# A change to a kernel

A Trainium2 kernel in raw Bass. Each change is traced through the code before it is run; then its result is given, and at the end why.

## The inputs

From the reference program:

~~~python
kernel_name = 'mk_adj_preln_d1_adj_r2_cb8bfc'
_drawn_inputs = setup_inputs
def setup_inputs(seed: int=0):
    np.random.seed(seed)
    _w = jnp.asarray
    def _rec_inputs():
        import jax
        import jax.numpy as jnp
        _gk = jax.random.key(seed)
        x = -0.0002928 + 1 * jax.random.normal(jax.random.fold_in(_gk, 1), (4096, 256), jnp.float32)
        _a = jax.random.bernoulli(jax.random.fold_in(_gk, 2), 0.000976562, (4096, 4096))
        adj = _a.astype(jnp.int32)
        return (x, adj)
    x, adj = _rec_inputs()
    def _L0_gnn_setup():
        import jax, jax.numpy as jnp
        import numpy as np
        N_X, N_NEIGH, D_IN, D_HID, D_OUT = (4096, 4096, 256, 32, 128)
        NEG_BIG = -9000000000000000.0
        key = jax.random.key(seed)
        ks = jax.random.split(key, 16)
        s_in = 1.0 / np.sqrt(D_IN)
        s_hid = 1.0 / np.sqrt(D_HID)
        return {'x': jax.random.normal(ks[0], (N_X, D_IN), jnp.float32), 'neigh': jax.random.normal(ks[1], (N_NEIGH, D_IN), jnp.float32), 'adj': jax.random.randint(ks[2], (N_X, N_NEIGH), 0, 2, jnp.int32), 'Wx1': jax.random.uniform(ks[3], (D_IN, D_HID), jnp.float32, -s_in, s_in), 'bx1': jnp.zeros((D_HID,), jnp.float32), 'Wx2': jax.random.uniform(ks[4], (D_HID, D_HID), jnp.float32, -s_hid, s_hid), 'bx2': jnp.zeros((D_HID,), jnp.float32), 'Wn1': jax.random.uniform(ks[5], (D_IN, D_HID), jnp.float32, -s_in, s_in), 'bn1': jnp.zeros((D_HID,), jnp.float32), 'Wn2': jax.random.uniform(ks[6], (D_HID, D_HID), jnp.float32, -s_hid, s_hid), 'bn2': jnp.zeros((D_HID,), jnp.float32), 'Wv': jax.random.uniform(ks[7], (D_IN, D_OUT), jnp.float32, -s_in, s_in), 'bv': jnp.zeros((D_OUT,), jnp.float32), 'Wfx': jax.random.uniform(ks[8], (D_IN, D_OUT), jnp.float32, -s_in, s_in), 'bfx': jnp.zeros((D_OUT,), jnp.float32)}
    _L0_gnn_all = _L0_gnn_setup()
    _L0_gnn_in = {k: v for k, v in _L0_gnn_all.items() if k in ('neigh', 'Wx1', 'bx1', 'Wx2', 'bx2', 'Wn1', 'bn1', 'Wn2', 'bn2', 'Wv', 'bv', 'Wfx', 'bfx')}
    del _L0_gnn_all
    return {'x': x, 'adj': adj, 'L0_gnn_neigh': _L0_gnn_in['neigh'], 'L0_gnn_Wx1': _L0_gnn_in['Wx1'], 'L0_gnn_bx1': _L0_gnn_in['bx1'], 'L0_gnn_Wx2': _L0_gnn_in['Wx2'], 'L0_gnn_bx2': _L0_gnn_in['bx2'], 'L0_gnn_Wn1': _L0_gnn_in['Wn1'], 'L0_gnn_bn1': _L0_gnn_in['bn1'], 'L0_gnn_Wn2': _L0_gnn_in['Wn2'], 'L0_gnn_bn2': _L0_gnn_in['bn2'], 'L0_gnn_Wv': _L0_gnn_in['Wv'], 'L0_gnn_bv': _L0_gnn_in['bv'], 'L0_gnn_Wfx': _L0_gnn_in['Wfx'], 'L0_gnn_bfx': _L0_gnn_in['bfx']}
def setup_inputs(seed=0):
    import zlib
    import numpy as np
    out = dict(_drawn_inputs(seed))
    spreads = {'L0_gnn_bx1': (0.0, 2.0),
     'L0_gnn_bx2': (0.0, 0.585),
     'L0_gnn_bn1': (0.0, 2.0),
     'L0_gnn_bn2': (0.0, 2.0),
     'L0_gnn_bv': (0.0, 0.1),
     'L0_gnn_bfx': (0.0, 0.1)}
    factors = {'L0_gnn_Wx1': 8.0, 'L0_gnn_Wx2': 8.0, 'L0_gnn_Wn1': 8.0, 'L0_gnn_Wn2': 8.0}
    for name, (base, spread) in spreads.items():
        noise = np.random.default_rng([zlib.crc32(name.encode()), seed]).standard_normal(out[name].shape)
        drawn = base * np.exp(spread * noise) if base else spread * noise
        out[name] = jnp.asarray(drawn.astype(out[name].dtype))
    for name, factor in factors.items():
        out[name] = (out[name] * factor).astype(out[name].dtype)
    return out
~~~

## The kernel

This version passes the check below. Parts that the changes do not touch are left out, as marked.

~~~python
import concourse.bass as bass
from concourse import mybir
from contextlib import ExitStack
def preln_gnn(nc, x, adj, neighT, wide, hidden, out):
    f32, bf16, f16, i32, u32 = (mybir.dt.float32, mybir.dt.bfloat16, mybir.dt.float16, mybir.dt.int32,
                                mybir.dt.uint32)
    ALU = mybir.AluOpType
    ACT = mybir.ActivationFunctionType
    AX = mybir.AxisListType
    P = 128
    N, D = x.shape
    M = adj.shape[1]
    KD = D // P
    R = 4
    G = N // (P * R)
    NT = N // P
    GW = P * R
    H = hidden.shape[0]
    DO = D // 2
    TW = DO + H
    MC = M // P
    Q = M // 512
    BIG = float(2 ** 100)
    EPS = 1e-5
    CELL = 512
    NK = M // CELL
    SEG = 4
    NC = SEG * 8
    NCAND = 3 * NC
    RANKS = 16
    J = 3
    X = RANKS - J
    CH = 2
    E = R * CH
    EXPBITS = 0x7F800000
    ROWBASE = (127 + 9) * 512
    NONE = 8192
    PKX, PKS, PKR, PKQ = 0, X, X + 1, X + 2
    PKW = X + 2 + H
# ... lines 40 to 43 left out
    PARTS = [[(0, R // 2), (R // 2, R)]] * G
    ROOTS = [(0, 1), (1, 3), (3, 5), (5, 7), (7, 8)]
    ROOTS_BY = [next(n for n, (g0, g1) in enumerate(ROOTS) if g0 <= g < g1) + 1 for g in range(G)]
    PARTS_BY = [sum(len(PARTS[i]) for i in range(g + 1)) for g in range(G)]
    ctx = ExitStack()
    with ctx:
        def sb(name, shape, dt=f32):
            return ctx.enter_context(nc.sbuf_tensor(name, shape, dt))
        def sem(name):
            return ctx.enter_context(nc.semaphore(name))
        table = nc.dram_tensor("table", (M + 1, TW), f32).ap()
# ... lines 55 to 59 left out
        before = sb("before", [P, P], bf16)
# ... lines 61 to 98 left out
        NA = 3
        NB = 3
# ... lines 101 to 137 left out
        NCB = 3
# ... lines 139 to 141 left out
        prod = wide_all[:, 0:R * J * H].rearrange("p (r j h) -> p r j h", r=R, j=J)
        prodx = sb("prodx", [P, E, H])
        rawscore = sb("rawscore", [P, R, J])
# ... lines 145 to 158 left out
        flag = sb("flag", [1, 1], i32)
        spare = colsall[:].rearrange("p b r j w -> p (b r j w)")
        d_adjt = [adjt[b][:] for b in range(2)]
        L = adjt[2][:].bitcast(f32)
        naT = bitsall[:, 1:NB, :].rearrange("p b m -> p (b m)").bitcast(f32)[0:H + 1, :]
        masked = bits[0]
        V = spare[:, 0:MC * DO].rearrange("p (c d) -> p c d", d=DO)
        na = spare[:, MC * DO:MC * TW].rearrange("p (c h) -> p c h", h=H)
        negpart = [spare[:, MC * TW + 512 * k:MC * TW + 512 * (k + 1)] for k in range(2)]
        PT = [spare[:, MC * TW + 512 * (2 + k):MC * TW + 512 * (3 + k)] for k in range(2)]
        d_q = hgrp[:].rearrange("p r d -> p (r d)")[:, 0:R * (H + 1)].rearrange("p (r h) -> p r h", r=R)
        xag = rowsT[0][0:H + 1, 0, :]
        TAIL = MC * TW + 512 * 4
# ... lines 172 to 178 left out
        psS = [ctx.enter_context(nc.psum_tensor(f"psS{b}", [P, 512], f32)) for b in range(2)]
        psT2 = ctx.enter_context(nc.psum_tensor("psT2", [P, 1024], f32))
        psT = [psT2[:, 512 * k:512 * (k + 1)] for k in range(KD)]
        psW = ctx.enter_context(nc.psum_tensor("psW", [P, 1024], f32))
        psE = ctx.enter_context(nc.psum_tensor("psE", [P, 512], f32))
        psO = ctx.enter_context(nc.psum_tensor("psO", [P, 512], f32))
# ... lines 185 to 195 left out
        psCheck = psE[:, 380:381]
# ... lines 197 to 200 left out
        NNW, NXW = 1, 3
# ... lines 202 to 249 left out
        start_made = sem("start_made")
        start_copied = sem("start_copied")
        ends_ready = sem("ends_ready")
        passed_ready = sem("passed_ready")
        pick_ready = sem("pick_ready")
        picked = sem("picked")
        got_ready = sem("got_ready")
        slot_ready = sem("slot_ready")
        slotx_ready = sem("slotx_ready")
        xsum_ready = sem("xsum_ready")
        xindex_ready = sem("xindex_ready")
        pickT_ready = sem("pickT_ready")
        away_from = sem("away_from")
        gathered = [sem(f"gathered{b}") for b in range(NCB)]
        xgathered = [sem(f"xgathered{b}") for b in range(NCB)]
        prod_ready = sem("prod_ready")
        prodx_ready = sem("prodx_ready")
        raw_ready = sem("raw_ready")
        xscore_ready = sem("xscore_ready")
        spread_ready = sem("spread_ready")
        spread_made = sem("spread_made")
        score_ready = sem("score_ready")
        leak_ready = sem("leak_ready")
        masked_ready = sem("masked_ready")
        smax_ready = sem("smax_ready")
        shifted = sem("shifted")
        exp_ready = sem("exp_ready")
        zsum_ready = sem("zsum_ready")
        zinv_ready = sem("zinv_ready")
        pnorm_ready = sem("pnorm_ready")
        back_made = sem("back_made")
# ... lines 281 to 287 left out
        check_step = sem("check_step")
        check_sum = sem("check_sum")
        flag_ready = sem("flag_ready")
        d_table = sem("d_table")
        d_naT = sem("d_naT")
# ... lines 293 to 312 left out
        NPC = 11
        def tiles(g):
            return slice(R * g, R * (g + 1))
        def groups(g0, g1):
            return slice(R * g0, R * g1)
        def exists(g):
            return 0 <= g < G
        block = ctx.enter_context(nc.Block())
        @block.sync
        def _(sp):
            def load_adj(t):
                if t >= NA:
                    sp.wait_ge(adj_read, t - NA + 1)
                sp.dma_start(adjt[t % NA][:], adj_v[t // R, :, t % R, :]).then_inc(adj_loaded[t % NA], 16)
            def load_x(g):
                sp.dma_start(xall[:, tiles(g), :], x_v[g]).then_inc(x_loaded[g], 16)
# ... lines 329 to 331 left out
            def store(g):
                sp.wait_ge(result_ready, g + 1)
                sp.dma_start(out_v[g], xall[:, tiles(g), :]).then_inc(out_stored, 16)
# ... lines 335 to 342 left out
            for t in range(NA + 1, NT):
# ... lines 344 to 346 left out
                if t % R == 1 and t >= 2 * R and t // R + 3 < G:
                    load_x(t // R + 3)
                if t >= 17 and t % R == 1:
                    store((t - 17) // R)
            for g in range(R, G):
                store(g)
            sp.wait_ge(flag_ready, 1)
            incomplete = sp.value_load(flag[0:1, 0:1], min_val=0, max_val=1)
            with sp.If(incomplete != 0):
                sp.dma_start(V, tab_r[:, :, 0:DO]).then_inc(d_table, 16)
# ... lines 357 to 359 left out
                def dense_loads(g, last):
                    sp.wait_ge(d_right, R * g + 1)
                    sp.dma_start(xres, x_v[g, :, :, DO:D]).then_inc(d_xres, 16)
                    for r in range(2, R):
                        sp.wait_ge(d_mask, R * g + r - 1)
                        sp.dma_start(d_adjt[r % 2], adj_v[g, :, r, :]).then_inc(d_adj[r % 2], 16)
                    for r in range(0 if last else 2):
                        sp.wait_ge(d_mask, R * g + r + 3)
                        sp.dma_start(d_adjt[r], adj_v[g + 1, :, r, :]).then_inc(d_adj[r], 16)
# ... lines 369 to 373 left out
        def _(pool):
            nfilled = [0]
            def fill(t, v):
                nc.gpsimd.memset(t, v).then_inc(filled, 1)
                nfilled[0] += 1
            def select(m, op, fill_, base, mult=1, step=-1, n=P):
                pool.wait_ge(filled, nfilled[0])
                nc.gpsimd.affine_select(out=m, in_=m, compare_op=op, fill=fill_, base=base,
                                        pattern=[[step, n]], channel_multiplier=mult).then_inc(filled, 1)
                nfilled[0] += 1
            def count_up(t, n, base, mult=0, step=1):
                nc.gpsimd.iota(t, pattern=[[step, n]], base=base, channel_multiplier=mult,
                               allow_small_or_imprecise_dtypes=True).then_inc(consts_ready, 1)
            def add_values(j):
                pool.wait_ge(tab_ready, j + 1)
                pool.wait_ge(vsum_added, j)
                nc.gpsimd.tensor_tensor(vsum, vsum, tab[j][:, :, 0:DO], ALU.add).then_inc(vsum_added, 1)
            def roots(n):
                g0, g1 = ROOTS[n]
                ts = groups(g0, g1)
                pool.wait_ge(var_ready, R * g1)
                nc.gpsimd.tensor_scalar(vareps[:, ts], meanvar[:, ts, 1], EPS, None, ALU.add).then_inc(vareps_ready, 1)
                pool.wait_ge(vareps_ready, n + 1)
                nc.gpsimd.tensor_tensor(rstd[:, ts], vareps[:, ts], halfneg[:, 0:R * (g1 - g0)], ALU.pow).then_inc(rstd_ready, 1)
            def gather(g):
                b = g % NCB
                def own(r):
                    for j in range(J):
                        nc.gpsimd.indirect_dma_start(cols[b][:, r, j, :], None, table[:, :],
                                                     bass.IndirectOffsetOnAxis(ap=index[g % 2][:, r, j:j + 1], axis=0),
                                                     bounds_check=bound, oob_is_err=False).then_inc(gathered[b], 16)
                def others():
                    pool.wait_ge(xindex_ready, g + 1)
                    for e in range(E):
                        nc.gpsimd.indirect_dma_start(cols[b][:, e // CH, J + e % CH, :], None, table[:, :],
                                                     bass.IndirectOffsetOnAxis(ap=xindex[:, e:e + 1], axis=0),
                                                     bounds_check=bound, oob_is_err=False).then_inc(xgathered[b], 16)
                if g >= NCB:
                    pool.wait_ge(mixed, g - NCB + 1)
                for i, (r0, r1) in enumerate(PARTS[g]):
                    if i == 1 and g in (0, 1, 3, 5):
                        roots((0, 1, 3, 5).index(g) + 1)
                    pool.wait_ge(index_ready, PARTS_BY[g] - len(PARTS[g]) + i + 1)
                    for r in range(r0, r1):
                        if r == 2 and g == G - 1:
                            others()
                        own(r)
                if g < G - 1:
                    others()
            fill(ident[:], 0.0)
            select(ident[:], ALU.not_equal, 1.0, 0)
            fill(vsum, 0.0)
            fill(identb[:], 0.0)
            fill(before[:], 1.0)
            fill(nowhere[:], float(2 ** 20))
            fill(unused[:], -BIG)
            select(identb[:], ALU.not_equal, 1.0, 0)
            select(before[:], ALU.is_ge, 0.0, -1, -1, 1)
            count_up(colcode[:], CELL, 0)
            count_up(colno[:], CH * P, 0)
            count_up(rowno[:], P, 1)
            count_up(colid[:], 1, 0, 1)
            nc.gpsimd.iota(negslot[:], pattern=[[P, CH], [-1, X]], base=0, channel_multiplier=0,
                           allow_small_or_imprecise_dtypes=True).then_inc(consts_ready, 1)
            pool.wait_ge(filled, nfilled[0])
            nc.gpsimd.memset(nowhere[:, 0:1], float(M + 257)).then_inc(consts_ready, 1)
            nc.gpsimd.memset(unused[:, 0:1], 0.0).then_inc(consts_ready, 1)
# ... lines 441 to 446 left out
            for j in range(G):
                add_values(j)
                if j == 5:
                    roots(0)
            pool.wait_ge(vmean_copied, 1)
            nc.gpsimd.dma_start(table[M:M + 1, :], vmean[:]).then_inc(mean_stored, 16)
            for j in range(G):
                pool.wait_ge(table_stored[j], 16)
            pool.wait_ge(mean_stored, 16)
            pool.wait_ge(consts_ready, NPC + 1)
            pool.wait_ge(wide_made, G)
            bound = pool.to_reg(M)
            for g in range(G):
                gather(g)
        @block.tensor
        def _(pe):
            def turn_x(g):
                pe.wait_ge(h_ready, R * (g + 1))
                if g == 0:
                    pe.wait_ge(filled, 2)
                    pe.wait_ge(tab_ready, G)
                if g > 0:
                    pe.wait_ge(T_copied, g)
                    pe.wait_ge(txT_copied, g)
                    pe.wait_ge(q_ready, g)
                for k in range(KD):
                    for r in range(R):
                        last = nc.tensor.transpose(psT[k][:, r * P:(r + 1) * P], hgrp[:, r, k * P:(k + 1) * P], ident[:])
                last.then_inc(turned, 1)
            def wide_n(j):
                pe.wait_ge(n_loaded[j], 16)
                if j >= 2:
                    pe.wait_ge(tab_ready, j - 1)
                for r in range(R):
                    for k in range(KD):
                        o = 512 * (r // 2) + TW * (r % 2)
                        last = nc.tensor.matmul(psN[j % 2][:, o:o + TW], staged[:, j, k, r * P:(r + 1) * P],
                                                wide_w["n"][:, k, :], start=k == 0, stop=k == KD - 1)
                last.then_inc(wide_made, 1)
            def wide_x(g):
                pe.wait_ge(T_copied, g + 1)
                if g == 0:
                    pe.wait_ge(tab_ready, G)
                    pe.wait_ge(bias_ready, 10)
                else:
                    pe.wait_ge(tanh_x, g)
                for r in range(R):
                    o = 512 * (r // 2) + TW * (r % 2)
                    if r % 2 == 0:
                        nc.tensor.matmul(psW[:, o:o + 2 * TW], onesb[:], bias_rows[:].rearrange("p b w -> p (b w)"),
                                         start=True, stop=False)
                    for k in range(KD):
                        last = nc.tensor.matmul(psW[:, o:o + TW], rowsT[g % 2][:, k, r * P:(r + 1) * P],
                                                wide_w["x"][:, k, :], start=False, stop=r % 2 == 1 and k == KD - 1)
                last.then_inc(wide_made, 1)
            def turn_tx(g):
                pe.wait_ge(tanh_x, g + 1)
                nc.tensor.transpose(psTx, tx[:], ident[:]).then_inc(tx_turned, 1)
            def make_q(g):
                pe.wait_ge(txT_copied, g + 1)
                nc.tensor.matmul(psQ, onesrow, qb[:].rearrange("p r h -> p (r h)"), start=True, stop=False)
                nc.tensor.matmul(psQ, txT[:], qw[:].rearrange("p r h -> p (r h)"), start=False,
                                 stop=True).then_inc(q_made, 1)
            def prepare():
                nc.tensor.matmul(psPrep, w2xT, w2nT, start=True, stop=True).then_inc(qw_made, 1)
            def prepare_bias():
                pe.wait_ge(qw_ready, 1 + R)
                nc.tensor.matmul(psPrep[0:1, :], b2x, w2nT, start=True, stop=True).then_inc(qw_made, 1)
            def search(t):
                b, c = t % 2, t % NB
                pe.wait_ge(adj_read, t + 1)
                if t >= 2:
                    pe.wait_ge(cells_kept, SEG * (t - 1))
                nc.tensor.matmul(psS[b][:], ones16[:], colcode[:], start=True, stop=False)
                for k in range(NK):
                    last = nc.tensor.matmul(psS[b][:], bitdiag[:, k, :], bits[c][:, k * CELL:(k + 1) * CELL],
                                            start=False, stop=k == NK - 1)
                last.then_inc(searched, 1)
            def place_extra(g):
                pe.wait_ge(extra_ready, PARTS_BY[g])
                if g > 0:
                    pe.wait_ge(got_ready, g)
                else:
                    pe.wait_ge(vmean_copied, 1)
                    pe.wait_ge(qw_ready, 2 + R)
                nc.tensor.matmul(psStart, before[:], extra[:], start=True, stop=True).then_inc(start_made, 1)
            def pick_extra(g):
                pe.wait_ge(pick_ready, R * (g + 1))
                pe.wait_ge(start_copied, g + 1)
                pe.wait_ge(ends_ready, g + 1)
                pe.wait_ge(pkx_ready, PARTS_BY[g])
                pe.wait_ge(q_ready, g + 1)
                for e in range(E):
                    r, c = e // CH, e % CH
                    last = nc.tensor.matmul(psPick[:, e, :], pick[g % 2][:, r, c * P:(c + 1) * P], pk[:, R * g + r, 0:PKW],
                                            start=True, stop=True)
                last.then_inc(picked, 1)
            def spread_scores(g):
                pe.wait_ge(spread_ready, g + 1)
                pe.wait_ge(pickT_ready, g + 1)
                if g > 0:
                    pe.wait_ge(result_ready, g)
                for e in range(E):
                    last = nc.tensor.matmul(psSpread[:, e // CH, :], pickT[g % 2][:, e, :], spread[:, e, :],
                                            start=e % CH == 0, stop=e % CH == CH - 1)
                last.then_inc(spread_made, 1)
            def give_back(g):
                pe.wait_ge(pnorm_ready, g + 1)
                for e in range(E):
                    r, c = e // CH, e % CH
                    last = nc.tensor.matmul(psBack[:, e, :], pick[g % 2][:, r, c * P:(c + 1) * P], pnorm[:, r, J:RANKS],
                                            start=True, stop=True)
                last.then_inc(back_made, 1)
            def mix(g):
                b = g % NCB
                pe.wait_ge(xweighted, g + 1)
                pe.wait_ge(backx_ready, g + 1)
                for e in range(E):
                    r, c = e // CH, e % CH
                    last = nc.tensor.matmul(psMix[:, r, :], pickT[g % 2][:, e, :], cols[b][:, r, J + c, 0:DO],
                                            start=c == 0, stop=c == CH - 1)
                last.then_inc(mixed, 1)
            def check():
                pe.wait_ge(check_step, 6)
                nc.tensor.matmul(psCheck, onesf[:], badsum[:], start=True, stop=True).then_inc(check_sum, 1)
            def keep_warm(n):
                pe.wait_ge(cells_kept, SEG * NT)
                for k in range(n):
                    nc.tensor.matmul(psS[0][:], bitdiag[:, k % NK, :], bits[(NT - 1) % NB][:, 0:CELL], start=True, stop=True)
# ... lines 576 to 587 left out
            last.then_inc(mean_made, 1)
            prepare_bias()
            turn_x(0)
            search(1)
            wide_x(0)
            search(2)
            turn_tx(0)
            make_q(0)
            search(3)
            place_extra(0)
            search(R)
            pick_extra(0)
            turn_x(1)
            for i in range(-1, G):
                f = i + 2
                if i >= 0 and exists(i + 1):
                    place_extra(i + 1)
                if exists(f):
                    search(R * f + 1)
                if i >= 0 and exists(i + 1):
                    pick_extra(i + 1)
                if exists(i):
                    spread_scores(i)
                if i == G - 1:
                    check()
                    keep_warm(10)
                    pe.wait_ge(prod_ready, G)
                    keep_warm(8)
                if exists(f):
                    search(R * f + 2)
                    wide_x(f)
                if exists(i):
                    give_back(i)
                if i == G - 1:
                    keep_warm(6)
                if exists(f):
                    search(R * f + 3)
                if exists(i):
                    mix(i)
                if exists(f):
                    turn_tx(f)
                    make_q(f)
                if exists(f + 1):
                    search(R * (f + 1))
                    turn_x(f + 1)
            pe.wait_ge(flag_ready, 1)
            incomplete = pe.value_load(flag[0:1, 0:1], min_val=0, max_val=1)
            with pe.If(incomplete != 0):
                pe.wait_ge(result_ready, G)
# ... lines 637 to 644 left out
                with pe.Fori(0, G) as g:
                    pe.wait_ge(d_qcopied, g + 1)
                    pe.sem_inc(pe_gate, 1)
                    for r in range(R):
                        last = nc.tensor.transpose(dbank[5][0:H + 1, r * P:(r + 1) * P], d_q[:, r, :], ident[:])
                    last.then_inc(d_qturned, 1)
                    pe.wait_ge(d_xag, g + 1)
                    for r in range(R):
# ... lines 653 to 659 left out
                        def weights_T(u):
                            pe.wait_ge(d_pt[u % 2], (Q // 2) * t + u // 2 + 1)
                            for c in range(4):
                                last = nc.tensor.transpose(dbank[2 + u % 2][:, c * P:(c + 1) * P],
                                                           L[:, (4 * u + c) * P:(4 * u + c + 1) * P], ident[:])
                            last.then_inc(d_xpose, 1)
# ... lines 666 to 668 left out
                        for u in range(Q):
# ... lines 670 to 672 left out
                            for c in range(4):
                                last = nc.tensor.matmul(dbank[4][:, 0:DO], PT[u % 2][:, c * P:(c + 1) * P], V[:, 4 * u + c, :],
                                                        start=(u == 0 and c == 0), stop=(u == Q - 1 and c == 3))
                        last.then_inc(d_agg, 1)
        @block.scalar
        def _(act):
# ... lines 679 to 683 left out
            def read_adj(t):
                act.wait_ge(adj_loaded[t % NA], 16 * (t // NA + 1))
                if t >= NB:
                    act.wait_ge(searched, t - NB + 1)
                if t == NB - 1:
                    act.wait_ge(vsum_added, 6)
                    for j in range(3, 6):
                        act.wait_ge(table_stored[j], 16)
                nc.scalar.activation(bits[t % NB], adjt[t % NA][:], ACT.Relu,
                                     accum_out=adjsum[:, t:t + 1]).then_inc(adj_read, 1)
            def copy_T(g):
                act.wait_ge(turned, g + 1)
                if g >= 2:
                    act.wait_ge(wide_made, G + g - 1)
                else:
                    act.wait_ge(vsum_added, g + 2)
                    act.wait_ge(table_stored[g + 1], 16)
                nc.scalar.activation(rowsT[g % 2][:].rearrange("p k w -> p (k w)"), psT2[:], ACT.Copy).then_inc(T_copied, 1)
            def tanh_rows(j):
                act.wait_ge(tab_ready, j + 1)
                nc.scalar.activation(tab[j][:, :, DO:TW], tab[j][:, :, DO:TW], ACT.Tanh).then_inc(tanh_n, 1)
                act.wait_ge(tanh_n, j + 1)
                act.dma_start(tab_w[j], tab[j]).then_inc(table_stored[j], 16)
            def normalise(g):
                act.wait_ge(shift_ready, g + 1)
                act.wait_ge(x_loaded[g], 16)
                if g > 0:
                    act.wait_ge(turned, g)
                else:
                    act.wait_ge(vsum_added, 1)
                    act.wait_ge(table_stored[0], 16)
                for r in range(R):
                    t = R * g + r
                    nc.scalar.activation(hgrp[:, r, :], xall[:, t, :], ACT.Relu, scale=rstd[:, t:t + 1],
                                         bias=shift[:, t:t + 1]).then_inc(h_ready, 1)
            def tanh_hid(g):
                act.wait_ge(left_ready, g + 1)
                if g > 0:
                    act.wait_ge(tx_turned, g)
                nc.scalar.activation(tx[:].rearrange("p (a c h) -> p a c h", a=2, c=2), psW_v[:, :, :, DO:TW],
                                     ACT.Tanh).then_inc(tanh_x, 1)
            def copy_txT(g):
                act.wait_ge(tx_turned, g + 1)
                if g > 0:
                    act.wait_ge(q_made, g)
                nc.scalar.activation(txT[:], psTx, ACT.Copy).then_inc(txT_copied, 1)
            def keep_picked(g):
                act.wait_ge(picked, g + 1)
                if g >= 2:
                    act.wait_ge(prodx_ready, g - 1)
                nc.scalar.activation(got[g % 2][:], psPick, ACT.Copy).then_inc(got_ready, 1)
            def extra_rows(g):
                b = g % 2
                act.wait_ge(got_ready, g + 1)
                if g >= 2:
                    act.wait_ge(mixed, g - 1)
                if g == 1:
                    for j in (6, 7):
                        act.wait_ge(table_stored[j], 16)
                for e in range(E):
                    nc.scalar.activation(pickT[b][:, e, :], rowno[:], ACT.Square, bias=got[b][:, e, PKR:PKR + 1]).then_inc(away_from, 1)
                act.wait_ge(away_from, E * (g + 1))
                nc.scalar.activation(pickT[b], pickT[b], ACT.Relu, bias=1.0, scale=-1.0).then_inc(pickT_ready, 1)
            def exponentials(g):
                act.wait_ge(shifted, g + 1)
                nc.scalar.activation(prob[:], masked_s[:], ACT.Exp).then_inc(exp_ready, 1)
# ... lines 750 to 764 left out
            for i in range(-1, G):
# ... lines 766 to 783 left out
                if exists(f + 1):
                    read_adj(R * (f + 1) + 1)
            act.wait_ge(flag_ready, 1)
            incomplete = act.value_load(flag[0:1, 0:1], min_val=0, max_val=1)
            with act.If(incomplete != 0):
# ... lines 789 to 814 left out
        def _(dve):
            def table_rows(j):
                dve.wait_ge(wide_made, j + 1)
                if j == 0:
                    dve.wait_ge(n_weights_loaded, 16 * NNW)
                nc.vector.tensor_tensor(tab[j].rearrange("p (a c) w -> p a c w", a=2), psN_v[j % 2],
                                        bias_n.unsqueeze(1).unsqueeze(1).to_broadcast([P, 2, 2, TW]),
                                        ALU.add).then_inc(tab_ready, 1)
            def moments(g):
                dve.wait_ge(x_loaded[g], 16)
                if g > 0:
                    dve.wait_ge(var_ready, R * g)
                for r in range(R):
                    nc.vector.bn_stats(stats[:, r, :], xall[:, R * g + r, :]).then_inc(stats_ready, 1)
                dve.wait_ge(stats_ready, R * (g + 1))
                for r in range(R):
                    nc.vector.bn_aggr(meanvar[:, R * g + r, :], stats[:, r, :]).then_inc(var_ready, 1)
            def shifts(g):
                dve.wait_ge(rstd_ready, ROOTS_BY[g])
                dve.wait_ge(var_ready, R * (g + 1))
                nc.vector.scalar_tensor_tensor(shift[:, tiles(g)], meanvar[:, tiles(g), 0], -1.0, rstd[:, tiles(g)],
                                               ALU.mult, ALU.mult).then_inc(shift_ready, 1)
            def left_half(g):
                dve.wait_ge(wide_made, G + g + 1)
                dve.wait_ge(h_ready, R * (g + 1))
                xl = xall[:, tiles(g), 0:DO].rearrange("p (a c) w -> p a c w", a=2)
                nc.vector.tensor_tensor(xl, psW_v[:, :, :, 0:DO], xl, ALU.add).then_inc(left_ready, 1)
            def keep_q(g):
                dve.wait_ge(q_made, g + 1)
                nc.vector.tensor_copy(pk[:, tiles(g), PKQ:PKW + 1], psQ.rearrange("p (r h) -> p r h", r=R)).then_inc(q_ready, 1)
            def cells(t):
                g, r = t // R, t % R
                dve.wait_ge(searched, t + 1)
                if g > 0 and r == 0:
                    dve.wait_ge(replaced, R * g)
                for s in range(SEG):
                    w = CELL // SEG
                    nc.vector.max(cand[:, r, 8 * s:8 * s + 8], psS[t % 2][:, s * w:(s + 1) * w]).then_inc(cells_kept, 1)
            def rank(g, part):
# ... lines 854 to 859 left out
                for k in range(2):
                    have = cand[:, r0:r1, k * NC:(k + 1) * NC]
                    if k:
                        dve.wait_ge(rest_ready, 2 * q + k)
                    nc.vector.tensor_scalar(topbits[:, r0:r1], have.bitcast(i32), EXPBITS, None, ALU.bitwise_and).then_inc(bits_split, 1)
                    dve.wait_ge(bits_split, 2 * q + k + 1)
                    nc.vector.tensor_tensor(cand[:, r0:r1, (k + 1) * NC:(k + 2) * NC], have, topbits[:, r0:r1].bitcast(f32),
# ... lines 867 to 876 left out
            def decode(g, part):
# ... lines 878 to 884 left out
                if q > 0:
                    dve.wait_ge(pkx_ready, q)
                nc.vector.tensor_scalar(codebits[:, rs], cb, EXPBITS, None, ALU.bitwise_and).then_inc(code_split, 1)
                nc.vector.tensor_scalar(codeband[:, rs], cb, 23, 9, ALU.logical_shift_right, ALU.logical_shift_left).then_inc(code_split, 1)
                nc.vector.tensor_scalar(taken[:, rs], cd, float(CELL), None, ALU.is_ge).then_inc(taken_ready, 1)
                dve.wait_ge(code_split, 3 * q + 1)
                nc.vector.tensor_tensor(codelow[:, rs], cd, codebits[:, rs].bitcast(f32), ALU.subtract).then_inc(code_split, 1)
# ... lines 892 to 895 left out
                dve.wait_ge(code_split, 3 * q + 3)
                nc.vector.tensor_scalar(coden[:, rs], codelow[:, rs], CELL - 1, None, ALU.bitwise_and).then_inc(coden_ready, 1)
                dve.wait_ge(taken_ready, q + 1)
                nc.vector.tensor_reduce(count[:, ts], taken[:, rs], AX.X, ALU.add).then_inc(counted, 1)
                dve.wait_ge(coden_ready, q + 1)
                nc.vector.scalar_tensor_tensor(place[:, rs], codeband[:, rs], float(-ROWBASE), coden[:, rs], ALU.add, ALU.add).then_inc(place_ready, 1)
                dve.wait_ge(counted, q + 1)
                nc.vector.tensor_scalar(extra[:, rs], count[:, ts], float(-J), 0.0, ALU.add, ALU.max).then_inc(extra_ready, 1)
                dve.wait_ge(place_ready, q + 1)
                dve.wait_ge(away_ready, q + 1)
                nc.vector.tensor_tensor(index[b][:, rs], place[:, rs], away[:, rs], ALU.add).then_inc(index_ready, 1)
                nc.vector.tensor_scalar(pk[:, ts, PKX:PKX + X], place[:, rs, J:RANKS], -1.0, float(NONE), ALU.mult,
                                        ALU.add).then_inc(pkx_ready, 1)
            def extra_places(g):
                b = g % 2
                dve.wait_ge(start_made, g + 1)
                nc.vector.tensor_copy(pk[:, tiles(g), PKS], psStart).then_inc(start_copied, 1)
                nc.vector.tensor_tensor(ends[:, tiles(g)], psStart, extra[:], ALU.add).then_inc(ends_ready, 1)
                dve.wait_ge(ends_ready, g + 1)
                if g > 0:
                    dve.wait_ge(pick_ready, R * g)
                for r in range(R):
                    nc.vector.tensor_scalar(passed[:, r, :], colno[:], ends[:, R * g + r:R * g + r + 1], None,
                                            ALU.is_ge).then_inc(passed_ready, 1)
                for r in range(R):
# ... lines 921 to 923 left out
            def extra_index(g):
# ... lines 925 to 931 left out
                                               ALU.subtract, ALU.is_equal).then_inc(slot_ready, 1)
                dve.wait_ge(slot_ready, g + 1)
                nc.vector.tensor_tensor(slotx[:], slot[b][:], got[b][:, :, PKX:PKX + X], ALU.mult).then_inc(slotx_ready, 1)
                dve.wait_ge(slotx_ready, g + 1)
                nc.vector.tensor_reduce(xsum[:], slotx[:], AX.X, ALU.add).then_inc(xsum_ready, 1)
                dve.wait_ge(xsum_ready, g + 1)
                nc.vector.tensor_scalar(xindex[:], xsum[:], -1.0, float(NONE), ALU.mult, ALU.add).then_inc(xindex_ready, 1)
            def own_products(g):
                b = g % NCB
                dve.wait_ge(gathered[b], 16 * R * J * (g // NCB + 1))
                nc.vector.tensor_tensor(prod, cols[b][:, :, 0:J, DO:TW],
                                        pk[:, tiles(g), PKQ:PKW].unsqueeze(2).to_broadcast([P, R, J, H]),
                                        ALU.mult).then_inc(prod_ready, 1)
            def own_scores(g):
                b = g % NCB
                if g < G - 1:
                    own_products(g)
                dve.wait_ge(xgathered[b], 16 * E * (g // NCB + 1))
                nc.vector.tensor_tensor(prodx[:].rearrange("p (r c) h -> p r c h", c=CH), cols[b][:, :, J:J + CH, DO:TW],
                                        got[g % 2][:, :, PKQ:PKW].rearrange("p (r c) h -> p r c h", c=CH),
                                        ALU.mult).then_inc(prodx_ready, 1)
                def sum_own():
                    dve.wait_ge(prod_ready, g + 1)
                    nc.vector.tensor_reduce(rawscore[:], prod, AX.X, ALU.add).then_inc(raw_ready, 1)
                if g < G - 1:
                    sum_own()
                dve.wait_ge(prodx_ready, g + 1)
                nc.vector.tensor_reduce(xscore[:], prodx[:], AX.X, ALU.add).then_inc(xscore_ready, 1)
                dve.wait_ge(xscore_ready, g + 1)
                nc.vector.tensor_tensor(spread[:], slot[g % 2][:], xscore[:].unsqueeze(2).to_broadcast([P, E, X]),
                                        ALU.mult).then_inc(spread_ready, 1)
                if g == G - 1:
                    dve.wait_ge(check_sum, 1)
                    nc.vector.tensor_scalar(flag[:], psCheck[0:1, :], 0.0, None, ALU.is_gt).then_inc(flag_ready, 1)
                    own_products(g)
                    sum_own()
                dve.wait_ge(raw_ready, g + 1)
                nc.vector.tensor_tensor(score[:, :, 0:J], rawscore[:], pk[:, tiles(g), PKW:PKW + 1].to_broadcast([P, R, J]),
                                        ALU.add).then_inc(score_ready, 1)
            def softmax_in(g):
                dve.wait_ge(spread_made, g + 1)
                nc.vector.tensor_tensor(score[:, :, J:RANKS], psSpread, pk[:, tiles(g), PKW:PKW + 1].to_broadcast([P, R, X]),
                                        ALU.add).then_inc(score_ready, 1)
                dve.wait_ge(score_ready, 2 * g + 2)
                nc.vector.scalar_tensor_tensor(leak[:], score[:], 0.01, score[:], ALU.mult, ALU.max).then_inc(leak_ready, 1)
                dve.wait_ge(leak_ready, g + 1)
                nc.vector.tensor_tensor(leak[:], leak[:], unmask[g % 2][:], ALU.add).then_inc(masked_ready, 1)
                dve.wait_ge(masked_ready, g + 1)
                nc.vector.tensor_reduce(smax[:], leak[:], AX.X, ALU.max).then_inc(smax_ready, 1)
                dve.wait_ge(smax_ready, g + 1)
                nc.vector.tensor_tensor(masked_s[:], leak[:], smax[:].unsqueeze(2).to_broadcast([P, R, RANKS]),
                                        ALU.subtract).then_inc(shifted, 1)
            def softmax_out(g):
                dve.wait_ge(exp_ready, g + 1)
                nc.vector.tensor_reduce(zsum[:], prob[:], AX.X, ALU.add).then_inc(zsum_ready, 1)
                dve.wait_ge(zsum_ready, g + 1)
                nc.vector.reciprocal(zinv[:], zsum[:]).then_inc(zinv_ready, 1)
                dve.wait_ge(zinv_ready, g + 1)
                nc.vector.tensor_tensor(pnorm[:], prob[:], zinv[:].unsqueeze(2).to_broadcast([P, R, RANKS]),
                                        ALU.mult).then_inc(pnorm_ready, 1)
            def own_sum(g, js):
                b = g % NCB
                dve.wait_ge(pnorm_ready, g + 1)
                dve.wait_ge(h_ready, R * (g + 1))
                for j in js:
                    for r in range(R):
                        if j > 0:
                            dve.wait_ge(own_added, R * (J * g + j - 1) + r + 1)
                        xr = xall[:, R * g + r, DO:D]
                        nc.vector.scalar_tensor_tensor(xr, cols[b][:, r, j, 0:DO], pnorm[:, r, j:j + 1], xr,
                                                       ALU.mult, ALU.add).then_inc(own_added, 1)
            def weigh_extra(g):
                b = g % NCB
                dve.wait_ge(back_made, g + 1)
                nc.vector.tensor_tensor(backx[:], psBack, slot[g % 2][:], ALU.mult).then_inc(backx_ready, 1)
                dve.wait_ge(backx_ready, g + 1)
                nc.vector.tensor_reduce(xprob[:], backx[:], AX.X, ALU.add).then_inc(xprob_ready, 1)
                dve.wait_ge(xprob_ready, g + 1)
                theirs = cols[b][:, :, J:J + CH, 0:DO]
                nc.vector.tensor_tensor(theirs, theirs, xprob[:].rearrange("p (r c) -> p r c", c=CH).unsqueeze(3).to_broadcast([P, R, CH, DO]),
                                        ALU.mult).then_inc(xweighted, 1)
            def result(g):
                dve.wait_ge(mixed, g + 1)
                xr = xall[:, tiles(g), DO:D]
                dve.wait_ge(own_added, R * J * (g + 1))
                nc.vector.tensor_tensor(xr, psMix, xr, ALU.add).then_inc(result_ready, 1)
            def prepare():
                dve.wait_ge(qw_made, 1)
                dve.wait_ge(qw_ready, 1)
                for r in range(R):
                    nc.vector.tensor_copy(qw[r * H:(r + 1) * H, r, :], psPrep[r * H:(r + 1) * H, 0:H + 1]).then_inc(qw_ready, 1)
            def prepare_bias():
                dve.wait_ge(qw_made, 2)
                nc.vector.tensor_copy(qb[:], psPrep[0:1, 0:H + 1].unsqueeze(1).to_broadcast([1, R, H + 1])).then_inc(qw_ready, 1)
# ... lines 1026 to 1044 left out
            for k in range(NK):
                nc.vector.tensor_scalar(bitdiag[:, k, :], ident[:], float(CELL * 2 ** k), None,
                                        ALU.mult).then_inc(bitdiag_ready, 1)
            nc.vector.memset(onesb[:], 1.0).then_inc(bias_ready, 1)
# ... lines 1049 to 1074 left out
            for i in range(-1, G):
# ... lines 1076 to 1089 left out
                    softmax_out(i)
                if exists(i):
                    own_sum(i, range(J if i < G - 1 else J - 1))
                if exists(i + 3):
                    shifts(i + 3)
                if exists(f):
                    if len(PARTS[f]) > 1:
                        rank(f, 0)
                        decode(f, 0)
                    left_half(f)
                    cells(R * f + 2)
                if exists(i):
                    weigh_extra(i)
                if i == G - 1:
                    own_sum(i, [J - 1])
                if i == -1:
                    moments(3)
                if exists(i + 5):
                    moments(i + 5)
                if exists(f):
                    cells(R * f + 3)
                if exists(i):
                    result(i)
                if exists(f):
                    rank(f, len(PARTS[f]) - 1)
                    keep_q(f)
                    decode(f, len(PARTS[f]) - 1)
                if i == G - 2:
                    dve.wait_ge(adj_read, NT)
                    nc.vector.tensor_tensor(bad[:, 0, :], adjsum[:], count[:], ALU.not_equal).then_inc(check_step, 1)
                    nc.vector.tensor_scalar(bad[:, 1, :], ends[:], float(CH * P), None, ALU.is_gt).then_inc(check_step, 1)
                    dve.wait_ge(check_step, 4)
                    nc.vector.tensor_reduce(badsum[:], bad[:], AX.XY, ALU.add).then_inc(check_step, 2)
            dve.wait_ge(flag_ready, 1)
            incomplete = dve.value_load(flag[0:1, 0:1], min_val=0, max_val=1)
            with dve.If(incomplete != 0):
                dve.sem_inc(d_leaky, 2)
                dve.sem_inc(d_pt[1], 1)
                dve.sem_inc(d_right, 1)
                dve.sem_inc(d_rinv, 1)
                nc.vector.memset(naT[H:H + 1, :], 1.0).then_inc(d_naT_copied, 1)
                for q in range(Q):
                    dve.wait_ge(d_naT, q + 1)
                    nc.vector.tensor_copy(naT[0:H, q * 512:(q + 1) * 512], dbank[q % 2][0:H, :]).then_inc(d_naT_copied, 1)
                with dve.Fori(0, G) as g:
                    for r in range(R):
# ... lines 1136 to 1138 left out
                        for q in range(Q):
                            dve.wait_ge(d_neg, Q * t + q + 1)
                            dve.sem_inc(dve_gate, 1)
                            nc.vector.tensor_tensor_reduce(out=L[:, q * 512:(q + 1) * 512], in0=dbank[q % 2],
                                                           in1=negpart[q % 2], scale=1.0, scalar=-3.0e38,
                                                           op0=ALU.add, op1=ALU.max,
                                                           accum_out=cmax[:, q:q + 1]).then_inc(d_leaky, 1)
                        dve.wait_ge(d_leaky, Q * (t + 1) + 2)
                        nc.vector.tensor_reduce(rmax[:], cmax[:], AX.X, ALU.max).then_inc(d_rmax, 1)
                        dve.wait_ge(d_rmax, t + 1)
                        nc.vector.tensor_scalar(nmax[:], rmax[:], -1.0, None, ALU.mult).then_inc(d_nmax, 1)
                        for u in range(1, Q, 2):
                            dve.wait_ge(d_xpose, Q * t + u + 1)
# ... lines 1152 to 1159 left out
                        nc.vector.scalar_tensor_tensor(right[:, r, :], dbank[4][:, 0:DO], rinv[:], xres[:, r, :],
                                                       ALU.mult, ALU.add).then_inc(d_right, 1)
_WEIGHTS = ["Wx1", "bx1", "Wx2", "bx2", "Wn1", "bn1", "Wn2", "bn2", "Wv", "bv", "Wfx", "bfx"]
def kernel(**inputs):
# ... lines 1164 to 1170 left out
    P, R = 128, 4
    M, D = neigh.shape
    H = Wx1.shape[1]
    neighT = neigh.reshape(M // (P * R), P, R, D // P, P).transpose(0, 4, 3, 2, 1).reshape(M // (P * R), P, D // P, P * R)
    def by_rows(w):
        return w.reshape(D // P, P, -1).transpose(1, 0, 2).reshape(P, -1)
    width = (2 * D // P + 1) * (D // 2 + H)
    wide = np.zeros((P + 1, width), x.dtype)
    wide[:P] = np.concatenate([by_rows(np.concatenate([Wv, Wn1], 1)), np.tile(np.concatenate([bv, bn1]), (P, 1)),
                               by_rows(np.concatenate([Wfx, Wx1], 1))], 1)
    wide[P, :D // 2 + H] = np.concatenate([bfx, bx1])
    hidden = np.concatenate([np.tile(Wx2.T, (1, R)), Wn2.T, bn2[:, None], bx2[:, None]], 1)
    for name, a in (("x", x), ("adj", adj), ("neighT", neighT), ("wide", wide), ("hidden", hidden)):
        a = np.ascontiguousarray(a)
        arrays[name] = a
        args.append(nc.dram_tensor(name, a.shape, mybir.dt.from_np(a.dtype), kind="ExternalInput").ap())
    args.append(nc.dram_tensor("out", arrays["x"].shape, mybir.dt.float32, kind="ExternalOutput").ap())
# ... lines 1188 to 1190 left out
~~~

## The check

Each version is built for the chip and then run in the instruction-level simulator with its race detector on. The run must end, and the outputs must be finite and agree with the reference within bounds. A version can fail by a data race, a semaphore race, a deadlock, NaN or inf, wrong values, a read of memory that it has not written, or a refusal by the build. The simulator fills memory that was never written with NaN and refuses most reads of bytes that still belong to an earlier tile.

## Change 1, to the kernel above

~~~diff
--- before.py
+++ after.py
@@ -262,6 +262,7 @@
         away_from = sem("away_from")
         gathered = [sem(f"gathered{b}") for b in range(NCB)]
         xgathered = [sem(f"xgathered{b}") for b in range(NCB)]
+        last_rows = sem("last_rows")
         prod_ready = sem("prod_ready")
         prodx_ready = sem("prodx_ready")
         raw_ready = sem("raw_ready")
@@ -405,6 +406,8 @@
                 def others():
                     pool.wait_ge(xindex_ready, g + 1)
                     for e in range(E):
+                        if g == G - 1 and e == E - 2:
+                            pool.sem_inc(last_rows, 1)
                         nc.gpsimd.indirect_dma_start(cols[b][:, e // CH, J + e % CH, :], None, table[:, :],
                                                      bass.IndirectOffsetOnAxis(ap=xindex[:, e:e + 1], axis=0),
                                                      bounds_check=bound, oob_is_err=False).then_inc(xgathered[b], 16)
@@ -415,11 +418,8 @@
                         roots((0, 1, 3, 5).index(g) + 1)
                     pool.wait_ge(index_ready, PARTS_BY[g] - len(PARTS[g]) + i + 1)
                     for r in range(r0, r1):
-                        if r == 2 and g == G - 1:
-                            others()
                         own(r)
-                if g < G - 1:
-                    others()
+                others()
             fill(ident[:], 0.0)
             select(ident[:], ALU.not_equal, 1.0, 0)
             fill(vsum, 0.0)
@@ -600,25 +600,31 @@
             turn_x(1)
             for i in range(-1, G):
                 f = i + 2
+                if i == G - 2:
+                    keep_warm(8)
                 if i >= 0 and exists(i + 1):
                     place_extra(i + 1)
+                if i == G - 2:
+                    keep_warm(7)
                 if exists(f):
                     search(R * f + 1)
                 if i >= 0 and exists(i + 1):
                     pick_extra(i + 1)
+                if i == G - 1:
+                    pe.wait_ge(last_rows, 1)
+                    keep_warm(12)
                 if exists(i):
                     spread_scores(i)
                 if i == G - 1:
                     check()
-                    keep_warm(10)
-                    pe.wait_ge(prod_ready, G)
-                    keep_warm(8)
+                if i >= G - 2:
+                    keep_warm(7)
                 if exists(f):
                     search(R * f + 2)
                     wide_x(f)
                 if exists(i):
                     give_back(i)
-                if i == G - 1:
+                if i >= G - 2:
                     keep_warm(6)
                 if exists(f):
                     search(R * f + 3)
@@ -944,27 +950,18 @@
                                         ALU.mult).then_inc(prod_ready, 1)
             def own_scores(g):
                 b = g % NCB
-                if g < G - 1:
-                    own_products(g)
+                own_products(g)
                 dve.wait_ge(xgathered[b], 16 * E * (g // NCB + 1))
                 nc.vector.tensor_tensor(prodx[:].rearrange("p (r c) h -> p r c h", c=CH), cols[b][:, :, J:J + CH, DO:TW],
                                         got[g % 2][:, :, PKQ:PKW].rearrange("p (r c) h -> p r c h", c=CH),
                                         ALU.mult).then_inc(prodx_ready, 1)
-                def sum_own():
-                    dve.wait_ge(prod_ready, g + 1)
-                    nc.vector.tensor_reduce(rawscore[:], prod, AX.X, ALU.add).then_inc(raw_ready, 1)
-                if g < G - 1:
-                    sum_own()
+                dve.wait_ge(prod_ready, g + 1)
+                nc.vector.tensor_reduce(rawscore[:], prod, AX.X, ALU.add).then_inc(raw_ready, 1)
                 dve.wait_ge(prodx_ready, g + 1)
                 nc.vector.tensor_reduce(xscore[:], prodx[:], AX.X, ALU.add).then_inc(xscore_ready, 1)
                 dve.wait_ge(xscore_ready, g + 1)
                 nc.vector.tensor_tensor(spread[:], slot[g % 2][:], xscore[:].unsqueeze(2).to_broadcast([P, E, X]),
                                         ALU.mult).then_inc(spread_ready, 1)
-                if g == G - 1:
-                    dve.wait_ge(check_sum, 1)
-                    nc.vector.tensor_scalar(flag[:], psCheck[0:1, :], 0.0, None, ALU.is_gt).then_inc(flag_ready, 1)
-                    own_products(g)
-                    sum_own()
                 dve.wait_ge(raw_ready, g + 1)
                 nc.vector.tensor_tensor(score[:, :, 0:J], rawscore[:], pk[:, tiles(g), PKW:PKW + 1].to_broadcast([P, R, J]),
                                         ALU.add).then_inc(score_ready, 1)
@@ -1102,6 +1099,8 @@
                     weigh_extra(i)
                 if i == G - 1:
                     own_sum(i, [J - 1])
+                    dve.wait_ge(check_sum, 1)
+                    nc.vector.tensor_scalar(flag[:], psCheck[0:1, :], 0.0, None, ALU.is_gt).then_inc(flag_ready, 1)
                 if i == -1:
                     moments(3)
                 if exists(i + 5):
~~~

### Trace

1. The hunks in order, with N=M=4096, P=128, R=4: G=8, NT=32, E=8, J=3, NCB=3.
   - A new semaphore `last_rows`.
   - `others()`: at g=7, e=6 Pool runs `pool.sem_inc(last_rows, 1)` before the seventh indirect DMA.
   - `gather`: at g=7 `others()` moves from before `own(2)` to after `own(3)`. It touches cols[1], `gathered[1]`, `xgathered[1]`.
   - PE loop: `keep_warm(8)` and `keep_warm(7)` around `place_extra(7)` at i=6, then the `last_rows` wait and `keep_warm(12)` before `spread_scores(7)` at i=7. `pe.wait_ge(prod_ready, G)` goes, and further warm matmuls are added at i=6 and 7. All write psS[0] and read bits[1] and bitdiag.
   - `own_scores`: group 7 takes the same order as the others (prod, rawscore), and the flag step leaves.
   - DVE loop: the flag step runs at i=7 after `own_sum(7, [2])`. It touches psCheck, `check_sum`, `flag_ready`.

2. Semaphore budget. One name is added to a list whose printed part is far from complete. The total cannot be formed here; one more is a small growth.

3. Can `last_rows` fail to arrive? PE waits for it at i=7. Pool reaches e=6 of `others()` in `gather(7)` after `pool.wait_ge(mixed, g - NCB + 1)` = 5, `index_ready` = PARTS_BY[7] = 16, and `xindex_ready` = 8.
   - `mixed` 5 comes from `mix(4)`, at PE i=4.
   - `index_ready` 16 comes from `decode(7, 1)`, at DVE i=5.
   - `xindex_ready` 8 comes from `extra_index(7)`. It uses `got[7 % 2]`, which `keep_picked(7)` writes after `picked` 8, issued by `pick_extra(7)` at PE i=6.
   None of the printed waits needs PE work of i=7. The head of `extra_index` is left out, and so is its place in the DVE loop. Before the change Pool also needed `xindex_ready` 8, and PE reached `spread_scores(7)` only after all of group 7's extra rows had landed. The new PE wait is therefore weaker than the `spread_ready` 8 wait right after it: `spread_ready` 8 needs `xgathered[1]` at 16*8*3 = 384, hence all eight DMAs issued, hence the increment executed. This closes deadlock for that wait without the unseen lines.

4. Could other increments meet `last_rows`? The condition `g == G - 1 and e == E - 2` holds once; the value goes 0 to 1, and the wait is for 1. No data access relies on it, so the sequencer increment need not mean a completed DMA.

5. Pool's new order in group 7. Does anything require the extra rows before `own(2)`? DVE now executes `own_products(7)`, waiting `gathered[1]` >= 16*4*3*3 = 576. Groups 1, 4 and 7 each add 12*16 = 192, total 576. Pool issues `own(2)` and `own(3)` without waiting for DVE's i=7, so DVE may wait there safely. The indices of r=2,3 come from index[1], covered by `index_ready` 16. Nothing rewrites index[1] or xindex after group 7. Moving `others()` later only lengthens the lifetime of xindex, which has no later writer.
   Destination reuse: cols[1] was group 4's; `mixed` 5 still stands at the top of `gather(7)`, before both kinds.

6. First `keep_warm(8)` at i=6: it waits `cells_kept` >= SEG*NT = 128. Who supplies the last four? `cells(31)`, at DVE i=5, f=7, needing `searched` 32. PE issues `search(28)` at i=4 (`search(R * (f + 1))`, f=6) and 29, 30, 31 at i=5. Before `cells(31)`, DVE needs `back_made` 6 for `weigh_extra(5)`, from `give_back(5)`, also PE i=5. PE's remaining i=5 work is `mix(5)`, needing `xweighted` 6 (before `cells(31)`), then `turn_tx(7)` and `make_q(7)`. `tanh_x` 8 needs `left_half(7)`, which comes before `cells(30)`; the ACT loop order is left out, but these waits are unchanged. DVE need not see anything from PE i=6 to finish `cells(31)`. The wait is met.

7. Do the warm matmuls overwrite live PSUM? They write psS[0] whole with `start=True`. Its last readers are the `max` instructions of `cells(30)`, whose completions are within the 128. A hidden view could alias psS[0], since lines 185 to 195 are left out. In the code before the change, `search(R * (f + 1))` (even t, so psS[0]) follows `mix(i)` with only a `cells_kept` wait, so an aliased psMix would be destroyed before `result(i)`. `keep_warm(10)` between `spread_scores(7)` and `give_back(7)` would destroy psSpread, and `keep_warm(6)` after `give_back(7)` would destroy psBack.
   psPick and psStart: new runs fall between `place_extra(7)` and `pick_extra(7)`, and after `pick_extra(7)`. `search(R*f+2)`, even, already came after `pick_extra(i+1)` with no `got_ready` wait, and `search(R)` followed `place_extra(0)`. psS[0] is a separate full 2 KiB allocation, so the DVE and ACT reads of other banks cannot collide with it.

8. Operands of the warm matmuls: bits[31 % 3] = bits[1], written by `read_adj(31)`. PE passed `adj_read` 32 in `search(31)`, and there is no `read_adj(32)`. `naT` overlays bits[1] only inside the fallback; DVE's memset there follows `result(7)`, which waits `mixed` 8, behind every warm matmul. MATMULs complete in program order, so that is ordered. bitdiag was used by the old late warm matmuls too.

9. DVE group 7 reordered. `own_products(7)` overwrites prod: the last reader is group 6's rawscore reduce, closed by `dve.wait_ge(raw_ready, g + 1)` in `own_scores(6)`. It reads pk's q columns from `keep_q(7)`. A same-engine read after write needs a completion; PE `pick_extra(7)` waited `q_ready` 8, then `picked`, then `got_ready` 8, whose data `extra_index(7)` consumed before `xindex_ready` 8; that chain precedes the extra rows. The exact wait is in left-out lines and may come through `own_scores`' predecessors; since DVE itself computes slotx from got, it must be there before xindex. rawscore's former reader, the score write of group 6, closed with `score_ready` 14 in `softmax_in(6)`. The new reduce keeps its wait `prod_ready` 8.

10. The removed `prod_ready` wait on PE: did it guard a buffer? `give_back(7)` still waits `pnorm_ready` 8, which depends through `score_ready` and `raw_ready` on prod. `mix(7)` still waits `xweighted` and `backx_ready`. It paced only warm matmuls.

11. The moved flag step. `check()` waits `check_step` 6, raised by DVE at i=6, and precedes `give_back(7)` on PE. DVE waits `check_sum` only after `weigh_extra(7)`, itself past `back_made` 8, so the sum exists. Could PE write psE, psCheck's bank, during this read? `mix(7)` can now run beside it. psMix covers R*DO = 512 fp32, a full bank. psPick is P x 8 x 47 = 376 columns, so psE[:, 380] fits just behind psPick and psStart. The `result_ready` wait in `spread_scores` puts psMix with psSpread, likely outside psE. Then no collision follows.
   Every engine's `flag_ready` wait stays after its main loop; SP's stores need `result_ready` 8, which DVE reaches after the flag.

12. Weighing: no data guard is lost, and every new wait has a supplier that does not need PE's later work. The riskiest new access is the early write of psS[0] at i=6, closed by `pe.wait_ge(cells_kept, SEG * NT)`; next is the flag read beside `mix(7)`, which rests on inferred bank placement. The forecast is a pass.

Verdict before the run: it passes the check (chance of passing: 89 in 100).

### Result

The version passed the check. It also gave the right result on a Trainium2 chip.

## Why change 1 passed

A near version failed with a semaphore race:

~~~text
SemaphoreRace: PE (I-1546) waits for semaphore $190 xgathered1 >= 336, which can be met by Pool (I-492) (incremented it to 272), Pool (I-493) (incremented it to 288), Pool (I-494) (incremented it to 304), Pool (I-495) (incremented it to 320), Pool (I-496) (incremented it to 336) and also by Pool (I-495) (incremented it to 320), Pool (I-496) (incremented it to 336), Pool (I-497) (incremented it to 352), Pool (I-498) (incremented it to 368), Pool (I-499) (incremented it to 384): on hardware the wait may pass after either.
~~~

From that version to this one:

~~~diff
--- before.py
+++ after.py
@@ -263,4 +263,5 @@
         gathered = [sem(f"gathered{b}") for b in range(NCB)]
         xgathered = [sem(f"xgathered{b}") for b in range(NCB)]
+        last_rows = sem("last_rows")
         prod_ready = sem("prod_ready")
         prodx_ready = sem("prodx_ready")
@@ -406,4 +407,6 @@
                     pool.wait_ge(xindex_ready, g + 1)
                     for e in range(E):
+                        if g == G - 1 and e == E - 2:
+                            pool.sem_inc(last_rows, 1)
                         nc.gpsimd.indirect_dma_start(cols[b][:, e // CH, J + e % CH, :], None, table[:, :],
                                                      bass.IndirectOffsetOnAxis(ap=xindex[:, e:e + 1], axis=0),
@@ -609,5 +612,5 @@
                     pick_extra(i + 1)
                 if i == G - 1:
-                    pe.wait_ge(xgathered[i % NCB], 16 * E * (i // NCB + 1) - 48)
+                    pe.wait_ge(last_rows, 1)
                     keep_warm(12)
                 if exists(i):
~~~

The easiest place to break is the new PE wait before `keep_warm(12)` in the last group, because it wants a point in the middle of Pool's run of indirect DMAs.

In the near version it was `pe.wait_ge(xgathered[i % NCB], 16 * E * (i // NCB + 1) - 48)`, which for i=7 is 384 - 48 = 336 on `xgathered1`. All eight DMAs of group 7 add 16 each to that semaphore, from 256 to 384. The message names PE (I-1546). It says the wait can be met by Pool (I-492) to (I-496), and also by (I-495) to (I-499). Any five of the eight completions give 336, so the value does not say which rows have landed. That rule is in the message. The DMA page agrees that DMAs in flight on one semaphore can fill each other's counts.

This version gives the point its own semaphore. `pool.sem_inc(last_rows, 1)` runs once, at g=7 and e=6, and `pe.wait_ge(last_rows, 1)` can be met only by it. It marks Pool's place in its issue order, not landed data. That suffices, because `keep_warm` reads only bitdiag and bits. The real consumer on DVE still waits the full `16 * E * (g // NCB + 1)`, 384, before `prodx`. The wait cannot hang: Pool reaches the increment without PE's work of i=7.

The trace in hindsight. Steps 3 and 4 decided it: the increment is issued once, has one source, and guards no data. The trace reached the pass, though it ranked the psS[0] write as riskier than the new wait.

Step 7 is false where it says `search(R * (f + 1))` follows `mix(i)` "with only a `cells_kept` wait". `search` also has `pe.wait_ge(adj_read, t + 1)`, and `turn_tx(f)` and `make_q(f)` stand between with `tanh_x` and `txT_copied` waits.

Steps 7 and 11 inferred the PSUM views from left-out lines, and step 9 left one wait on unseen lines. The pass settles these for the simulator; the chip run gave the right result but does not prove the ordering.

To carry over. When an engine must start at a point inside a run of DMAs, check that no wait sits at a partial count of the semaphore they share, unless each increment it does not count is ordered after the wait or after the increments it counts; a separate semaphore raised by the issuing engine is unambiguous, but of the DMAs that this engine has not waited for it shows issue only, and it must guard none of their data.
